# A change to a kernel

A Trainium2 kernel in raw Bass. Each change is traced through the code before it is run; then its result is given, and at the end why.

## The inputs

From the reference program:

~~~python
kernel_name = 'mk_early_fusion_d1_tok_img768_r4_ad33c6'
~~~

The reference program's inputs, by name, type and shape:

~~~text
x: float32 [4, 3, 64, 64]
txt: float32 [4, 128, 192]
L0_tok_W0: float32 [64, 48]
L0_tok_b0: float32 [64]
L0_tok_W1: float32 [64, 192]
L0_tok_b1: float32 [64]
L0_tok_W2: float32 [64, 768]
L0_tok_b2: float32 [64]
L0_tok_Wf: float32 [192, 192]
L0_tok_bf: float32 [192]
L0_tok_idx0: int32 [4096]
L0_tok_idx1: int32 [1024]
L0_tok_idx2: int32 [256]
L0_attn_in_proj_w: float32 [384, 192]
L0_attn_conv_w: float32 [192, 1, 4]
L0_attn_conv_b: float32 [192]
L0_attn_dt_w: float32 [192, 192]
L0_attn_dt_b: float32 [192]
L0_attn_B_w: float32 [16, 192]
L0_attn_C_w: float32 [16, 192]
L0_attn_A_log: float32 [192, 16]
L0_attn_D_param: float32 [192]
L0_attn_out_w: float32 [192, 192]
L0_attn_ln_g: float32 [192]
L0_attn_ln_b: float32 [192]
L0_ffn_Wr: float32 [8, 192]
L0_ffn_Wi: float32 [8, 768, 192]
L0_ffn_bi: float32 [8, 768]
L0_ffn_Wo: float32 [8, 192, 768]
L0_ffn_bo: float32 [8, 192]
~~~

## The kernel

This version passes the check below. Parts that the changes do not touch are left out, as marked.

~~~python
from contextlib import ExitStack
import concourse.bass as bass
import numpy as np
from concourse import mybir
F32 = mybir.dt.float32
BF16 = mybir.dt.bfloat16
I32 = mybir.dt.int32
U32 = mybir.dt.uint32
ALU = mybir.AluOpType
ACT = mybir.ActivationFunctionType
AX_X = mybir.AxisListType.X
P = 128
NB = 4
C = 192
CB = C - P
NJ = 3
L = NJ * P
NT = NJ * NB
EMB = 64
GROUP = 16
# ... lines 21 to 23 left out
S = 16
K = 4
U = 2 * L
E = 8
# ... lines 28 to 34 left out
CHUNK = P + K - 1
# ... lines 36 to 52 left out
C_ROW = C_ID + P
C_NEG = C_ROW + 2 * S
# ... lines 55 to 60 left out
C_LOG = C_EPS + 1
N_CST = C_LOG + len(LOG1P_PAIRS)
# ... lines 63 to 68 left out
H_W, H_CB, H_DTB, H_D, H_A = 0, 4, 5, 6, 7
# ... lines 70 to 73 left out
    for pair in range(2):
        for part in range(3):
# ... lines 76 to 97 left out
def interpolation(n_in, copies):
    pos = np.clip((np.arange(N_IMG) + 0.5) * (n_in / N_IMG) - 0.5, 0, n_in - 1)
    lo = np.floor(pos).astype(int)
    hi = np.minimum(lo + 1, n_in - 1)
# ... lines 102 to 108 left out
def build(nc, d, out):
    with ExitStack() as ctx:
        def sb(name, shape, dt=F32):
            return ctx.enter_context(nc.sbuf_tensor(name, shape, dt))
        def sem(name):
            return ctx.enter_context(nc.semaphore(name))
        cst = sb("cst", [P, N_CST])
# ... lines 116 to 118 left out
        b12 = sb("b12", [P, 1])
        warm_act = sb("warm_act", [P, 1])
        b0 = sb("b0", [EMB, 1])
        ip_a = sb("ip_a", [P, 2 * C])
        ip_b = sb("ip_b", [P, 2 * C])
# ... lines 124 to 126 left out
        wr = sb("wr", [P, 2, E])
        gb_c = sb("gb_c", [P, 2, 2])
        w_rt = sb("w_rt", [P, 2, 2 * E])
        w_b = sb("w_b", [P, 2, E])
        w_two = sb("w_two", [P, 2, 2 * E])
        g_sum = sb("g_sum", [P, E])
        b_sum = sb("b_sum", [P, E])
# ... lines 134 to 146 left out
        xt_a = sb("xt_a", [P, NB * P])
        xt_b = sb("xt_b", [P, 2 * P])
# ... lines 149 to 151 left out
        b_parts = sb("b_parts", [P, 2, L], BF16)
# ... lines 153 to 172 left out
        def early(parts, n):
            nonlocal taken
            taken += n
            assert taken <= (E - LATE) * W_E
            return w_all[0:parts, taken - n:taken]
        g0 = early(P, G0 * 12).rearrange("p (d r) -> p d r", d=G0)
        g1 = early(P, G1 * 48).rearrange("p (d r) -> p d r", d=G1)
# ... lines 180 to 189 stand in the diff
        w2T = early(PATCH[2], GROUP * EMB).rearrange("p (k e) -> p k e", k=GROUP)
        w0T = early(PATCH[0] * GROUP, EMB)
        w1T = early(96, 2 * EMB).rearrange("p (k e) -> p k e", k=2)
        wf_hi = early(P, C)
        wf_lo = early(EMB + 1, C)
        owt_a = early(P, C)
        owt_b = early(CB, C)
        ones_p = early(P, P)
# ... lines 198 to 204 left out
        hcs = [scan_buffer(6 * P) for _ in range(2)]
        c_sb = [scan_buffer(6 * P) for _ in range(RING)]
        squares = [scan_buffer(6 * CHUNK) for _ in LOG1P_PAIRS]
        rest = scan_buffer(2 * CHUNK)
        bc_rows = scan_buffer(2 * CHUNK)
# ... lines 210 to 253 left out
        ps = ctx.enter_context(nc.psum_tensor("ps", [P, 8, 512], F32))
# ... lines 255 to 266 left out
        ld_mix = sem("ld_mix")
        ld_exp = sem("ld_exp")
        gath12 = sem("gath12")
# ... lines 270 to 275 stand in the diff
        patch_sb = sem("patch_sb")
        fine_ps = sem("fine_ps")
        fine_sb = sem("fine_sb")
        fused_ps = sem("fused_ps")
        fused_sb = sem("fused_sb")
# ... lines 281 to 287 left out
        xn_ready = sem("xn_ready")
        xt_ps = sem("xt_ps")
        xt_ready = sem("xt_ready")
        x_ps = sem("x_ps")
        x_out = sem("x_out")
        z_ps = sem("z_ps")
        z_ready = sem("z_ready")
# ... lines 295 to 298 left out
        bc_copied = sem("bc_copied")
        bc_stored = sem("bc_stored")
        split_step = sem("split_step")
        abs_rdy = sem("abs_ready")
        linear_rdy = sem("linear_ready")
# ... lines 304 to 331 left out
        ones_set = sem("ones_set")
        w_sum_ps = sem("w_sum_ps")
        owt_ps = sem("owt_ps")
        owt_rdy = sem("owt_rdy")
        w_rt_step = sem("w_rt_step")
        rows_ps = sem("rows_ps")
        rows_rdy = sem("rows_rdy")
# ... lines 339 to 361 left out
        down_ps = sem("down_ps")
        y_rdy = sem("y_rdy")
        y_sent = sem("y_sent")
        sum_set = sem("sum_set")
        out_st = sem("out_st")
        N_TOK, N_IN, N_MIX = 11, 3, 12
# ... lines 368 to 374 stand in the diff
            return at % 6 == 5
        def pool_drives(at):
            return (at + 1) // 6
        def vector_drives(at):
            return at + 1 - pool_drives(at)
        def run_of(t3, n):
            lo, hi = RUNS[n]
            return (t3[:, 0:NB, lo:hi].rearrange("p (b k) n -> p b k n", b=2), t3[:, NB:6, lo:hi])
# ... lines 383 to 390 left out
        def x_high(n):
            return (3, 0) if n < 2 else (5, 256)
        def xt_bank(n):
# ... lines 394 to 399 stand in the diff
            return (0, 1, 2) if jt == 0 else (5, 4, 4)
        def six(b):
            return ps[:, b:b + 2, :].rearrange("p b n -> p (b n)")[:, 256:1024].rearrange("p (q n) -> p q n", q=6)
# ... lines 403 to 439 left out
        def _(sp):
# ... lines 441 to 460 left out
            def store_bc(n):
                sp.wait_ge(bc_copied, n + 1)
                lo, hi = RUNS[n]
# ... lines 464 to 540 left out
        def _(pool):
            pool.wait_ge(ld_idx, 16)
            def gather(dst, table, col, signal):
                pool.indirect_dma_start(dst, None, d[table], bass.IndirectOffsetOnAxis(
                    ap=gidx[:, col:col + 1].bitcast(U32), axis=0)).then_inc(signal, 16)
            for n in range(G2):
                gather(g2[:, n, :], "pix2", G0 + G1 + n, gath12)
            for n in range(G1):
# ... lines 549 to 554 stand in the diff
                nc.gpsimd.tensor_tensor(h_tok[:, JS[n], :, :], h_tok[:, JS[n], :, :],
                                        ln_gb[:, 1:2, :].to_broadcast([P, NB, C]), ALU.add).then_inc(hb_rdy, 1)
            def inserted_work(n, s):
                if n == 0:
                    if s == 4:
                        pool.wait_ge(xn_ready, 3)
                    elif s == 7:
                        pool.wait_ge(conv_step, 8 * 3)
                    elif s == 11:
                        pool.wait_ge(split_step, 5 * 3)
# ... lines 565 to 596 left out
            for i in range(MT):
# ... lines 598 to 606 left out
                pool.indirect_dma_start(sum_dram, bass.IndirectOffsetOnAxis(
                    ap=tok_row[:, i:i + 1].bitcast(U32), axis=0), y_out[:, i % 2, :], None,
                    compute_op=ALU.add).then_inc(y_sent, 16)
        @block.tensor
        def _(pe):
            def coarse_transposes():
                pe.wait_ge(rearr, 1)
                for b in range(NB):
                    mm = nc.tensor.transpose(ps[0:96, 0, P * b:P * b + P], r1[:, 96 * b:96 * b + 96], ident)
                mm.then_inc(coarse_ps, 1)
                for n in range(G2):
# ... lines 618 to 653 stand in the diff
                for o, ch in ((ps[:, 5, 0:E], slice(0, P)), (ps[0:CB, 5, E:2 * E], slice(P, C)),
                              (ps[CB:P, 5, E:2 * E], slice(P, C))):
                    nc.tensor.matmul(o, owt_a[:, ch], w_rt[:, 0, E:2 * E], start=True, stop=False)
                    mm = nc.tensor.matmul(o, owt_b[:, ch], w_rt[0:CB, 1, E:2 * E], start=False, stop=True)
                mm.then_inc(mixed_ps, 1)
            def coarse_levels():
                pe.wait_ge(ld_tok, 16 * N_TOK)
                pe.wait_ge(coarse_sb, 3)
                for kh in range(2):
                    nc.tensor.matmul(ps[0:EMB, 0, 0:256], w1T[:, kh, :], t1[:, 256 * kh:256 * kh + 256],
                                     start=(kh == 0), stop=(kh == 1))
                for k in range(GROUP):
                    mm = nc.tensor.matmul(ps[EMB:2 * EMB, 1, 0:64], w2T[:, k, :], t2[:, 64 * k:64 * k + 64],
                                          start=(k == 0), stop=(k == GROUP - 1))
# ... lines 668 to 679 stand in the diff
                pe.wait_ge(rearr, 2 + jt)
                if jt:
                    pe.wait_ge(abs_rdy, 4)
                    pe.wait_ge(linear_rdy, 4)
                for b in range(NB):
                    mm = nc.tensor.transpose(ps[0:48, patch_bank(jt)[0], P * b:P * b + P],
                                             r0[:, 48 * (NB * jt + b):48 * (NB * jt + b) + 48], ident)
                mm.then_inc(patch_ps, 1)
# ... lines 688 to 694 stand in the diff
                pe.wait_ge(coarse_sb, 7)
                if jt == 0:
                    pe.wait_ge(abs_rdy, 2)
                    pe.wait_ge(linear_rdy, 2)
                    pe.wait_ge(bc_copied, 1)
# ... lines 700 to 702 left out
                for h in range(2):
                    nc.tensor.matmul(ps[:, patch_bank(jt)[2] + h, 0:2 * C], i12[:, P * jt:P * jt + P],
                                     z12[:, 2 * C * h:2 * C * h + 2 * C], start=True, stop=False, skip_group_check=True)
            def fused_tokens(jt):
                pe.wait_ge(fine_sb, jt + 1)
                for b in range(NB):
                    mm = nc.tensor.matmul(ps[:, patch_bank(jt)[2] + b // 2, C * (b % 2):C * (b % 2) + C],
# ... lines 710 to 722 stand in the diff
                    for pair in range(2):
                        hb = CB * pair
                        mm = nc.tensor.matmul(ps[hb:hb + CB, b64, P * i:P * i + P], xn[:, j, 2 * pair + i, P:C], ident,
                                              start=True, stop=True)
                mm.then_inc(xt_ps, 1)
# ... lines 728 to 747 stand in the diff
                if n == 1:
                    pe.wait_ge(abs_rdy, 2)
                    pe.wait_ge(linear_rdy, 2)
                low_done, done = project(0, n, [ps[:, 4 + pair, 0:256] for pair in range(2)], *x_high(n))
                low_done.then_inc(x_ps, 1)
# ... lines 753 to 755 left out
            def u_rows(pair, n):
                hb, t = 64 * pair, slice(*RUNS[n])
# ... lines 758 to 760 left out
            def dt_low(n):
# ... lines 762 to 766 left out
                for pair in range(2):
                    hb = 64 * pair
                    mm = nc.tensor.matmul(o[pair], dw[hb:hb + 64, 1, 0:P], u_rows(pair, n)[1],
                                          start=False, stop=True, skip_group_check=True)
                mm.then_inc(dt_ps, 1)
            def dt_high_and_bc(n):
                bank = (3, 2) if n < 2 else (4, 5)
                if n == 1:
                    pe.wait_ge(fused_sb, 1)
                if n == 2:
# ... lines 777 to 783 stand in the diff
                                         start=True, stop=False, skip_group_check=True)
                    for pair in range(2):
                        hb = 64 * pair
                        mm = nc.tensor.matmul(two(ps[hb:hb + 64, bank[k], 0:2 * width(n)]), w[k][1][hb:hb + 64],
                                              u_rows(pair, n)[1], start=False, stop=True, skip_group_check=True)
                    mm.then_inc(dt_ps if k == 0 else bc_ps, 1)
            def keep_warm(n, bank):
                for _ in range(n):
                    nc.tensor.matmul(ps[:, bank, 0:256], ident, cst[:, 0:256], start=True, stop=True)
            pe.wait_ge(ld_cst, 16)
            keep_warm(WARM["input weights"], 0)
            norm_transposes(0)
# ... lines 796 to 812 stand in the diff
            keep_warm(1, 7)
# ... lines 814 to 820 stand in the diff
            pe.wait_ge(x_out, 4)
            dt_low(1)
# ... lines 823 to 828 stand in the diff
                if by_pool(at):
                    return
# ... lines 831 to 834 left out
                if s == 0:
                    pe.wait_ge(split_step, 5 * min(n + 2, 3))
                o, b = inner(wide(p)), chunk(b_parts, n)
# ... lines 838 to 841 left out
            def skip_term(n):
                if n == 0:
                    pe.wait_ge(diag_rdy, 1)
                    pe.wait_ge(z_ready, 2)
# ... lines 846 to 881 left out
            def out_projection(j, i):
# ... lines 883 to 887 left out
                for b in (i, 2 + i):
                    hb = 64 * (b // 2)
# ... lines 890 to 902 left out
            for at in range(STEPS):
                n, s = at // S, at % S
                spread_b(at)
                if n == 0:
                    if s == 1:
                        filler(4)
                        fine_level(1)
                    elif s == 2:
# ... lines 911 to 916 stand in the diff
                        x_projection(2)
                    elif s == 8:
                        pe.wait_ge(x_out, 6)
                        token_rows(2, 4, 0)
                        z_projection(2, 4)
                    elif s == 10:
                        pe.wait_ge(z_ready, 3)
# ... lines 924 to 1041 left out
        def _(act):
            def coarse_order():
                act.wait_ge(gath12, 16 * (G2 + G1))
                nc.scalar.activation(r1.rearrange("p (b d c) -> p d b c", b=NB, d=G1),
                                     g1.rearrange("p d (b c) -> p d b c", b=NB), ACT.Copy).then_inc(rearr, 1)
            def load_table(func):
                nc.scalar.activation(warm_act[:, :], cst[:, C_EPS:C_EPS + 1], func)
            def coarse_transposed():
                act.wait_ge(coarse_ps, 1)
                nc.scalar.activation(t1.rearrange("p (k b t) -> p b k t", k=2, b=NB),
                                     ps[0:96, 0, :].rearrange("p (b k t) -> p b k t", b=NB, k=2), ACT.Copy)\
                    .then_inc(coarse_sb, 1)
                act.wait_ge(coarse_ps, 2)
                for n in range(G2):
                    nc.scalar.activation(t2[:, 512 * n:512 * n + 512].rearrange("p (k b t) -> p b k t", k=8, b=NB),
                                         ps[0:48, 1 + n, :].rearrange("p (b k t) -> p b k t", b=NB, k=8), ACT.Copy)\
                        .then_inc(coarse_sb, 1)
# ... lines 1059 to 1066 stand in the diff
                    nc.scalar.activation(z12[:, 2 * C * h:2 * C * h + 2 * C], ps[0:80, 6 + h, 0:2 * C], ACT.Copy)\
# ... lines 1068 to 1087 stand in the diff
                    .then_inc(mixed_rdy, 1)
            def patch_order(jt):
                act.wait_ge(gath0[jt], 16 * GROUP)
                nc.scalar.activation(
                    r0[:, 192 * jt:192 * jt + 192].rearrange("p (b k c) -> p k b c", b=NB, k=GROUP),
                    g0[:, GROUP * jt:GROUP * jt + GROUP, :].rearrange("p k (b c) -> p k b c", b=NB),
                    ACT.Copy).then_inc(rearr, 1)
            def patches_transposed(jt):
                act.wait_ge(patch_ps, jt + 1)
                nc.scalar.activation(t0[:, 512 * jt:512 * jt + 512], ps[0:48, patch_bank(jt)[0], :], ACT.Copy).then_inc(patch_sb, 1)
            def fine_level(jt):
                act.wait_ge(fine_ps, jt + 1)
                if jt:
                    act.wait_ge(fused_ps, jt)
                nc.scalar.activation(ycat_lo[0:EMB, :], ps[0:EMB, patch_bank(jt)[1], :], ACT.Identity,
                                     bias=b0[:, 0:1]).then_inc(fine_sb, 1)
            def fused_tokens(jt):
                act.wait_ge(fused_ps, jt + 1)
                o = patch_bank(jt)[2]
                if jt == 0:
# ... lines 1108 to 1110 left out
                    nc.scalar.activation(h_tok[:, jt, 0:2, :].rearrange("p b c -> p (b c)"), ps[:, o, 0:2 * C], ACT.Copy)\
                        .then_inc(fused_sb, 1)
                    return
                nc.scalar.activation(h_tok[:, jt, :, :].rearrange("p (h b) c -> p h (b c)", h=2), ps[:, o:o + 2, 0:2 * C],
                                     ACT.Copy).then_inc(fused_sb, 1)
            def deviation(n):
                norm, j = NORMS[n]
                act.wait_ge(mean_rdy, n + 1)
                t = slice(NB * j, NB * j + NB)
                nc.scalar.activation(std[:, norm, t], mv[:, norm, t, 1], ACT.Sqrt, bias=cst[:, C_EPS:C_EPS + 1])\
# ... lines 1121 to 1131 stand in the diff
                b, at = x_high(n)
                act.wait_ge(x_ps, 2 * n + (2 if n == 2 else 1))
                nc.scalar.activation(x3[:, 0:NB, t].rearrange("p (b k) n -> p b k n", b=2),
                                     ps[:, 4:6, 0:256].rearrange("p b (k n) -> p b k n", k=2), ACT.Copy).then_inc(x_out, 1)
                act.wait_ge(x_ps, 2 * n + 2)
                nc.scalar.activation(x3[:, NB:6, t], ps[:, b, at:at + 256].rearrange("p (k n) -> p k n", k=2),
                                     ACT.Copy).then_inc(x_out, 1)
            def gate_of(n, bank):
                act.wait_ge(z_ps, n + 1)
                nc.scalar.activation(chunk(z3, JS[n]), six(bank), ACT.Silu).then_inc(z_ready, 1)
            def convolved_part(n, g):
                act.wait_ge(conv_step, 8 * n + K * (g + 1))
                nc.scalar.activation(run_of(u3, n)[g], run_of(y3, n)[g], ACT.Silu,
                                     bias=chan[:, g, H_CB:H_CB + 1]).then_inc(u_ready, 1)
# ... lines 1146 to 1148 left out
            def absolute(n, g):
                act.wait_ge(dt_ps, 2 * n + g + 1)
                nc.scalar.activation(run_of(dt3, n)[g], dt_bank(n)[g], ACT.Abs,
                                     bias=chan[:, g, H_DTB:H_DTB + 1]).then_inc(abs_rdy, 1)
            def linear(n, g):
                nc.scalar.activation(run_of(dtu3, n)[g], dt_bank(n)[g], ACT.Relu,
                                     bias=chan[:, g, H_DTB:H_DTB + 1]).then_inc(linear_rdy, 1)
            def b_and_c_rows(n):
                act.wait_ge(bc_ps, n + 1)
                if n:
                    act.wait_ge(split_step, 5 * n)
                    act.wait_ge(bc_stored, 32 * n)
                nc.scalar.activation(bc_rows[:, 0:2 * width(n)], bc_bank(n), ACT.Copy).then_inc(bc_copied, 1)
            def exponential(n):
                act.wait_ge(abs_rdy, 2 * n + 2)
                e = dt3[:, :, RUNS[n][0]:RUNS[n][1]]
                nc.scalar.activation(e, e, ACT.Exp, scale=-1.0).then_inc(exp_rdy, 1)
            def squares_of(n, start=0, stop=len(LOG1P_PAIRS)):
                act.wait_ge(exp_rdy, n + 1)
                if n:
                    act.wait_ge(log_step, 4 * n)
                for i in range(start, stop):
                    nc.scalar.activation(packed(squares[i], n, 6), dt3[:, :, RUNS[n][0]:RUNS[n][1]], ACT.Square,
                                         bias=cst[:, C_LOG + i:C_LOG + i + 1]).then_inc(square_rdy, 1)
            act.wait_ge(ld_cst, 16)
            load_table(ACT.Sqrt)
# ... lines 1175 to 1202 stand in the diff
            deviation(1)
            transposed(1)
            load_table(ACT.Silu)
            x_of(1)
            convolved_part(1, 0)
            gate_of(1, 6)
# ... lines 1209 to 1219 stand in the diff
                n, s = at // S, at % S
                if s == 0 or s == 1:
                    act.wait_ge(dt_rdy, min(n + 2, 3))
                if by_pool(at):
                    act.wait_ge(scanned, at - 1)
                    o = inner(wide(at % 2))
                    if n:
                        lead = segments(wide(at % 2))
                        nc.scalar.activation(lead[:, :, 1:2], lead[:, :, 0:1], ACT.Copy)
# ... lines 1229 to 1252 left out
            def router_rows(j):
                act.wait_ge(shift_rdy, j + 1)
                for t in range(NB * j, NB * j + NB):
                    ins = nc.scalar.activation(xf[:, t, 0:C], h_tok[:, j, t - NB * j, :], ACT.Identity,
                                               bias=shift[:, t:t + 1], scale=rstd[:, 2, t:t + 1])
                ins.then_inc(xf_rdy, 1)
# ... lines 1259 to 1262 left out
            for at in range(STEPS):
# ... lines 1264 to 1272 left out
                if n == 0:
                    if s == 0:
                        fine_level(1)
                    elif s == 3:
# ... lines 1277 to 1283 stand in the diff
                    elif s == 8:
                        act.wait_ge(z_ps, 3)
                        token_rows(2, 4, 0)
# ... lines 1287 to 1321 left out
            def hidden(i, p):
# ... lines 1323 to 1325 left out
                for f in range(FC):
                    ins = nc.scalar.activation(hid[p][:, P * f:P * f + P],
                                               ps[:, 2 + 2 * p + f // 3, P * (f % 3):P * (f % 3) + P],
                                               ACT.Gelu, bias=w_now[p][:, W_BI + f:W_BI + f + 1])
                ins.then_inc(hid_rdy, 1)
            hidden(0, 0)
            def expert_tile(i, q):
# ... lines 1333 to 1339 left out
                nc.scalar.activation(y_out[:, p, :], ps[:, 6 + p, 0:C], ACT.Copy,
                                     scale=gate_q[:, q:q + 1]).then_inc(y_rdy, 1)
            expert_loop(act, expert_tile)
        @block.vector
# ... lines 1344 to 1349 stand in the diff
            def scan_constants():
                rows = cst[:, C_ROW:C_ROW + 2 * S].rearrange("p (u s) -> p u s", u=2)
                v.tensor_copy(pick[:, 0:2, :, :].rearrange("p u s c -> p (u s) c"),
                              cst[:, C_ROW:C_ROW + 2 * S].rearrange("p (n o) -> p n o", o=1)
                              .to_broadcast([P, 2 * S, P])).then_inc(dve_set, 1)
                for half in range(2):
                    v.tensor_copy(pick[:, 2, :, 64 * half:64 * half + 64],
                                  rows[:, half, :].rearrange("p (s o) -> p s o", o=1).to_broadcast([P, S, 64]))\
                        .then_inc(dve_set, 1)
                v.memset(ones_e[:, :], 1.0).then_inc(dve_set, 1)
                for r in range(RING):
                    ins = v.memset(segments(decay[:, r, :])[:, :, 0:2], 0.0)
                ins.then_inc(dve_set, 1)
            groups = 0
            inverses = 0
            def means(src, first=0):
                nonlocal groups
                norm, j = NORMS[groups]
                for b in range(first, NB):
                    ins = v.bn_stats(stats[:, b, :], src[b])
                ins.then_inc(ln_step, 1)
                groups += 1
                dve.wait_ge(ln_step, groups - groups // (3 + 2 * NJ - 1))
                for b in range(NB):
                    ins = v.bn_aggr(mv[:, norm, NB * j + b, :], stats[:, b, :])
                ins.then_inc(mean_rdy, 1)
# ... lines 1376 to 1384 left out
            def normalise(norm, dst, src, t):
                return v.tensor_scalar(dst, src, mv[:, norm, t, 0:1], rstd[:, norm, t:t + 1], ALU.subtract, ALU.mult)
            def router_weights():
                def wide_e(a):
# ... lines 1389 to 1395 stand in the diff
                v.tensor_tensor(w_rt[:, :, E:2 * E], w_rt[:, :, 0:E], wide_e(gb_c[:, :, 0]), ALU.mult).then_inc(w_rt_step, 1)
                v.tensor_tensor(w_b[:, :, :], w_rt[:, :, 0:E], wide_e(gb_c[:, :, 1]), ALU.mult).then_inc(w_rt_step, 1)
                v.memset(w_two[:, :, :], 0.0).then_inc(w_rt_step, 1)
                dve.wait_ge(w_rt_step, 4)
                for half in range(2):
                    rows = slice(CB * half, CB * half + CB)
                    v.tensor_copy(w_two[rows, half, :], w_rt[rows, 1, :]).then_inc(w_rt_step, 1)
            def input_scores():
                dve.wait_ge(rows_rdy, NJ)
                v.tensor_tensor(p1[:, :, :], p1[:, :, :], std[:, 0, :].rearrange("p (t o) -> p t o", o=1)
                                .to_broadcast([P, NT, E]), ALU.mult).then_inc(p1_step, 1)
                dve.wait_ge(p1_step, 1)
                v.tensor_tensor(p1[:, :, :], p1[:, :, :], b_sum[:, :].rearrange("p (o e) -> p o e", o=1)
                                .to_broadcast([P, NT, E]), ALU.add).then_inc(p1_step, 1)
            def input_means(n):
                if n == 1:
                    dve.wait_ge(fused_ps, 1)
                    o = patch_bank(0)[2]
                    rows = [ps[:, o + b // 2, C * (b % 2):C * (b % 2) + C] for b in range(NB)]
                    for b in range(2):
                        ins = v.bn_stats(stats[:, b, :], rows[b])
                    ins.then_inc(low_stats, 1)
# ... lines 1418 to 1422 left out
                else:
                    dve.wait_ge(fused_sb, n)
                means([h_tok[:, JS[n], b, :] for b in range(NB)])
            def input_norm(n):
                j = JS[n]
# ... lines 1428 to 1433 stand in the diff
                v.tensor_scalar(run_of(dtu3, n)[g], dt_bank(n)[g], chan[:, g, H_DTB:H_DTB + 1], 0.0,
                                ALU.add, ALU.max).then_inc(linear_rdy, 1)
            def convolution(n):
                lo, hi = RUNS[n]
                for g, q in ((0, slice(0, NB)), (1, slice(NB, 6))):
                    at = 8 * n + K * g
                    dve.wait_ge(x_out, 2 * n + g + 1)
                    y = y3[:, q, lo:hi]
                    v.tensor_scalar(y, x3[:, q, lo + K - 1:hi + K - 1], chan[:, g, H_W + K - 1:H_W + K], None,
                                    ALU.mult).then_inc(conv_step, 1)
                    for k in range(K - 1):
                        dve.wait_ge(conv_step, at + k + 1)
                        v.scalar_tensor_tensor(y, x3[:, q, lo + k:hi + k], chan[:, g, H_W + k:H_W + k + 1], y,
                                               ALU.mult, ALU.add).then_inc(conv_step, 1)
            def split(n):
                lo, hi = RUNS[n]
                part = b_parts[:, :, lo:hi]
                rows, low = packed(bc_rows, n, 2), packed(rest, n, 2)
                dve.wait_ge(bc_copied, n + 1)
                v.tensor_copy(part, rows).then_inc(split_step, 1)
                dve.wait_ge(split_step, 5 * n + 1)
                v.scalar_tensor_tensor(low, part, cst[:, C_NEG:C_NEG + 1], rows, ALU.mult, ALU.add).then_inc(split_step, 1)
                dve.wait_ge(split_step, 5 * n + 2)
                v.tensor_copy(part, low).then_inc(split_step, 1)
                dve.wait_ge(split_step, 5 * n + 3)
                v.scalar_tensor_tensor(low, part, cst[:, C_NEG + 1:C_NEG + 2], low, ALU.mult, ALU.add)\
                    .then_inc(split_step, 1)
                dve.wait_ge(split_step, 5 * n + 4)
                v.tensor_copy(part, low).then_inc(split_step, 1)
            def softplus(n):
                lo, hi = RUNS[n]
# ... lines 1465 to 1472 left out
                dve.wait_ge(linear_rdy, 2 * n + 2)
                v.scalar_tensor_tensor(e, poly, LOG1P_SCALE, dtu, ALU.mult, ALU.add).then_inc(dt_rdy, 1)
                dve.wait_ge(dt_rdy, n + 1)
                v.tensor_tensor(dtu, e, u3[:, :, lo:hi], ALU.mult).then_inc(dtu_rdy, 1)
# ... lines 1477 to 1485 left out
            split(0)
            softplus(0)
            dve.wait_ge(a_exp, 1)
            v.tensor_scalar(a_neg[:, :, :], a_neg[:, :, :], -1.0, None, ALU.mult).then_inc(a_exp, 1)
            input_means(1)
            dve.wait_ge(fused_sb, 1)
            input_norm(1)
            dve.wait_ge(xt_ps, 4)
# ... lines 1494 to 1500 stand in the diff
            v.memset(segments(wide(1))[:, :, 0:2], 0.0).then_inc(lead_set, 1)
            softplus(1)
            def state_step(at):
                n, p = at // S, at % 2
                if at % S == 0:
                    dve.wait_ge(dtu_rdy, min(n + 2, 3))
# ... lines 1507 to 1511 left out
                else:
                    dve.wait_ge(b_wide, vector_drives(at))
                    v.tensor_tensor(inner(wide(p)), chunk(dtu3, n), inner(wide(p)), ALU.mult).then_inc(driven, 1)
# ... lines 1515 to 1521 left out
                v.tensor_tensor_scan(states[p], fade, drive, 0.0, ALU.mult, ALU.add).then_inc(scanned, 1)
# ... lines 1523 to 1535 left out
            def residual(j):
                dve.wait_ge(attn_ps, j + 1)
                means([attn_rows(j, b)[:, 0:C] for b in range(NB)])
                for b in range(NB):
                    ins = normed_rows(j, b)
# ... lines 1541 to 1554 left out
            def new_h(j):
                for b in range(NB):
                    t = NB * j + b
                    ins = v.scalar_tensor_tensor(h_tok[:, j, b, :], rr(b), rstd[:, 1, t:t + 1], h_tok[:, j, b, :],
# ... lines 1559 to 1567 left out
            def largest(j):
                for t in range(NB * j, NB * j + NB):
                    ins = v.max(top_v[:, t, :], logit[:, t, :])
                ins.then_inc(top_step, 1)
                dve.wait_ge(top_step, 2 * j + 1)
            def its_experts(j):
                for t in range(NB * j, NB * j + NB):
                    ins = v.max_index(top_i[:, t, :], top_v[:, t, :], logit[:, t, :])
# ... lines 1576 to 1820 left out
~~~

## The check

Each version is built for the chip and then run in the instruction-level simulator with its race detector on. The run must end, and the outputs must be finite and agree with the reference within bounds. A version can fail by a data race, a semaphore race, a deadlock, NaN or inf, wrong values, a read of memory that it has not written, or a refusal by the build. The simulator fills memory that was never written with NaN and refuses most reads of bytes that still belong to an earlier tile.

## Change 1, to the kernel above

~~~diff
--- before.py
+++ after.py
@@ -180,10 +180,12 @@
         g2 = early(P, G2 * 192).rearrange("p (d r) -> p d r", d=G2)
         r0 = early(P, 384)
         r1 = early(P, 384)
+        xt0_a = early(P, NB * P)
+        xt0_b = early(P, 2 * P)
         t0 = early(48, 1024)
         t1 = early(96, 512)
         t2 = early(48, 1024)
-        y12t = early(P, NB * 64)
+        y12t = early(P, NB * 80).rearrange("p (b t) -> p b t", b=NB)
         i12 = early(80, N_IMG)
         z12 = early(80, NB * C)
         ycat_lo = early(EMB + 1, NB * P)
@@ -270,6 +272,8 @@
         gath0 = [sem("gath0_0"), sem("gath0_1")]
         dve_set = sem("dve_set")
         rearr = sem("rearr")
+        rest_step = sem("rest_step")
+        half_normed = sem("half_normed")
         coarse_ps = sem("coarse_ps")
         coarse_sb = sem("coarse_sb")
         patch_ps = sem("patch_ps")
@@ -368,7 +372,7 @@
         JS = [2, 0, 1]
         RUNS = [(2 * P + K - 1, L), (0, P), (P, 2 * P + K - 1)]
         NORMS = [(0, 2), (0, 0), (0, 1), (1, 0), (2, 0), (1, 1), (2, 1), (1, 2), (2, 2)]
-        WARM = {"input weights": 10, "coarse levels": 2, "fine patches": 2, "patches": 7, "normed rows": 7, "convolution": 2,
+        WARM = {"input weights": 10, "coarse levels": 2, "gathered": 2, "normed rows": 7, "convolution": 1,
                 "first step": 10, "last rows": 11, "slots": 20, "bias rows": 1, "first tile": 4}
         STEPS = NJ * S
         def by_pool(at):
@@ -394,6 +398,8 @@
             return (7, 6) if n < 2 else (4, 5)
         def bc_bank(n):
             return ps[:, 2 if n < 2 else 5, 0:2 * width(n)]
+        def normed_t(n):
+            return (xt0_a, xt0_b) if n == 0 else (xt_a, xt_b)
         def packed(t, n, a):
             return t[:, 0:a * width(n)].rearrange("p (a n) -> p a n", a=a)
         def patch_bank(jt):
@@ -549,6 +555,25 @@
                 gather(g1[:, n, :], "pix1", G0 + n, gath12)
             for n in range(G0):
                 gather(g0[:, n, :], "pix0", n, gath0[n // GROUP])
+            def split(n):
+                lo, hi = RUNS[n]
+                part = b_parts[:, :, lo:hi]
+                rows, low = packed(bc_rows, n, 2), packed(rest, n, 2)
+                pool.wait_ge(bc_copied, n + 1)
+                nc.gpsimd.tensor_copy(part, rows).then_inc(split_step, 1)
+                pool.wait_ge(split_step, 5 * n + 1)
+                nc.gpsimd.tensor_scalar(low, part, cst[:, C_NEG:C_NEG + 1], None, ALU.mult).then_inc(rest_step, 1)
+                pool.wait_ge(rest_step, 1)
+                nc.gpsimd.tensor_tensor(low, low, rows, ALU.add).then_inc(split_step, 1)
+                pool.wait_ge(split_step, 5 * n + 2)
+                nc.gpsimd.tensor_copy(part, low).then_inc(split_step, 1)
+                pool.wait_ge(split_step, 5 * n + 3)
+                nc.gpsimd.tensor_scalar(rows, part, cst[:, C_NEG + 1:C_NEG + 2], None, ALU.mult).then_inc(rest_step, 1)
+                pool.wait_ge(rest_step, 2)
+                nc.gpsimd.tensor_tensor(low, low, rows, ALU.add).then_inc(split_step, 1)
+                pool.wait_ge(split_step, 5 * n + 4)
+                nc.gpsimd.tensor_copy(part, low).then_inc(split_step, 1)
+            split(1)
             pool.wait_ge(ld_mix, 16 * N_MIX)
             def add_shift(n):
                 pool.wait_ge(xn_ready, n + 1)
@@ -618,36 +643,36 @@
                     for b in range(NB):
                         mm = nc.tensor.transpose(ps[0:48, 1 + n, P * b:P * b + P], g2[:, n, 48 * b:48 * b + 48], ident)
                 mm.then_inc(coarse_ps, 1)
-            def router_weights():
+            def router_sums():
                 pe.wait_ge(ld_mix, 16 * N_MIX)
                 pe.wait_ge(ones_set, 1)
-                pe.wait_ge(z_ready, 1)
-                nc.tensor.matmul(ps[:, 6, 0:E], ones_p, wr[:, 0, :], start=True, stop=False)
-                nc.tensor.matmul(ps[:, 6, 0:E], ones_p[0:CB, :], wr[0:CB, 1, :], start=False, stop=True)\
+                pe.wait_ge(x_out, 2)
+                nc.tensor.matmul(ps[:, 5, 0:E], ones_p, wr[:, 0, :], start=True, stop=False)
+                nc.tensor.matmul(ps[:, 5, 0:E], ones_p[0:CB, :], wr[0:CB, 1, :], start=False, stop=True)\
                     .then_inc(w_sum_ps, 1)
+            def out_weights_transposed():
+                pe.wait_ge(fused_sb, 2)
                 for at, c in ((0, slice(0, P)), (256, slice(P, C))):
-                    o = ps[0:c.stop - c.start, 7, at:at + C]
+                    o = ps[0:c.stop - c.start, 5, at:at + C]
                     nc.tensor.matmul(o[:, 0:P], ow[:, 0, c], ident, start=True, stop=True)
                     mm = nc.tensor.matmul(o[:, P:C], ow[0:CB, 1, c], ident[0:CB, 0:CB], start=True, stop=True)
                 mm.then_inc(owt_ps, 1)
+            def weight_sums():
+                for at, lo, hi in ((128, w_rt[:, 0, E:2 * E], w_rt[0:CB, 1, E:2 * E]),
+                                   (128 + E, w_b[:, 0, :], w_b[0:CB, 1, :])):
+                    nc.tensor.matmul(ps[:, 4, at:at + E], ones_p, lo, start=True, stop=False)
+                    nc.tensor.matmul(ps[:, 4, at:at + E], ones_p[0:CB, :], hi, start=False, stop=True)
             def token_rows(n, bank, at):
+                low, high = normed_t(n)
                 for i in range(2):
                     o = ps[:, bank, at + 4 * E * i:at + 4 * E * i + 4 * E]
                     for half in range(2):
                         b = 2 * half + i
-                        nc.tensor.matmul(o[:, 2 * E * half:2 * E * half + 2 * E], xt_a[:, P * b:P * b + P], w_rt[:, 0, :],
+                        nc.tensor.matmul(o[:, 2 * E * half:2 * E * half + 2 * E], low[:, P * b:P * b + P], w_rt[:, 0, :],
                                          start=(half == 0), stop=False, skip_group_check=True)
-                    mm = nc.tensor.matmul(o, xt_b[:, P * i:P * i + P], w_two[:, :, :].rearrange("p h e -> p (h e)"),
+                    mm = nc.tensor.matmul(o, high[:, P * i:P * i + P], w_two[:, :, :].rearrange("p h e -> p (h e)"),
                                           start=False, stop=True, skip_group_check=True)
                 mm.then_inc(rows_ps, 1)
-            def first_rows():
-                pe.wait_ge(w_rt_step, 6)
-                pe.wait_ge(abs_rdy, 1)
-                pe.wait_ge(linear_rdy, 1)
-                for at, lo, hi in ((0, w_rt[:, 0, E:2 * E], w_rt[0:CB, 1, E:2 * E]), (E, w_b[:, 0, :], w_b[0:CB, 1, :])):
-                    nc.tensor.matmul(ps[:, 5, at:at + E], ones_p, lo, start=True, stop=False)
-                    nc.tensor.matmul(ps[:, 5, at:at + E], ones_p[0:CB, :], hi, start=False, stop=True)
-                token_rows(0, 5, 64)
             def mixed_weights():
                 attn_free(0)
                 pe.wait_ge(owt_rdy, 1)
@@ -668,12 +693,10 @@
                 mm.then_inc(coarse_ps, 1)
             def coarse_rows():
                 pe.wait_ge(coarse_sb, 5)
-                pe.wait_ge(w_rt_step, 1)
-                pe.wait_ge(owt_rdy, 1)
+                pe.wait_ge(ones_set, 1)
+                pe.wait_ge(z_ready, 1)
                 for b in range(NB):
-                    o = ps[:, 6 + b // 2, C * (b % 2):C * (b % 2) + C]
-                    nc.tensor.matmul(o[0:64, :], y12t[0:64, 64 * b:64 * b + 64], wf_hi[0:64, :], start=True, stop=True)
-                    mm = nc.tensor.matmul(o[64:80, :], y12t[64:128, 16 * b:16 * b + 16], wf_hi[64:128, :],
+                    mm = nc.tensor.matmul(ps[0:80, 6 + b // 2, C * (b % 2):C * (b % 2) + C], y12t[:, b, :], wf_hi,
                                           start=True, stop=True)
                 mm.then_inc(coarse_ps, 1)
             def patch_transposes(jt):
@@ -688,7 +711,7 @@
             def fine_level(jt):
                 pe.wait_ge(patch_sb, jt + 1)
                 if jt:
-                    pe.wait_ge(rows_rdy, 2)
+                    pe.wait_ge(rows_rdy, 1)
                 nc.tensor.matmul(ps[0:EMB, patch_bank(jt)[1], :], w0T, t0[:, 512 * jt:512 * jt + 512],
                                  start=True, stop=True).then_inc(fine_ps, 1)
             def interpolated(jt):
@@ -710,13 +733,16 @@
                                           ycat_lo[:, P * b:P * b + P], wf_lo, start=False, stop=True, skip_group_check=True)
                 mm.then_inc(fused_ps, 1)
             def norm_transposes(n):
-                pe.wait_ge(xn_ready, n + 1)
+                pe.wait_ge(half_normed, n + 1)
                 j, (a, b64) = JS[n], xt_bank(n)
                 if n == 1:
                     pe.wait_ge(coarse_sb, 7)
                 if n == 2:
-                    pe.wait_ge(fused_sb, 2)
+                    pe.wait_ge(owt_rdy, 1)
+                    pe.wait_ge(rows_rdy, 2)
                 for b in range(NB):
+                    if b == 2:
+                        pe.wait_ge(xn_ready, n + 1)
                     mm = nc.tensor.transpose(ps[:, a, P * b:P * b + P], xn[:, j, b, 0:P], ident)
                 mm.then_inc(xt_ps, 1)
                 for i in range(2):
@@ -728,20 +754,21 @@
             def project(xz, n, out_low, high_bank, at):
                 pe.wait_ge(xt_ready, 2 * n + 2)
                 low, high = slice(C * xz, C * xz + P), slice(C * xz + P, C * xz + C)
+                x_a, x_b = normed_t(n)
                 out_high = [ps[CB * pair:CB * pair + CB, high_bank, at:at + 256] for pair in range(2)]
                 for pair in range(2):
-                    nc.tensor.matmul(out_low[pair], ip_a[:, low], xt_a[:, 256 * pair:256 * pair + 256],
+                    nc.tensor.matmul(out_low[pair], ip_a[:, low], x_a[:, 256 * pair:256 * pair + 256],
                                      start=True, stop=False, skip_group_check=True)
                 for pair in range(2):
                     hb = CB * pair
-                    low_done = nc.tensor.matmul(out_low[pair], ip_b[hb:hb + CB, low], xt_b[hb:hb + CB, :],
+                    low_done = nc.tensor.matmul(out_low[pair], ip_b[hb:hb + CB, low], x_b[hb:hb + CB, :],
                                                 start=False, stop=True, skip_group_check=True)
                 for pair in range(2):
-                    nc.tensor.matmul(out_high[pair], ip_a[:, high], xt_a[:, 256 * pair:256 * pair + 256],
+                    nc.tensor.matmul(out_high[pair], ip_a[:, high], x_a[:, 256 * pair:256 * pair + 256],
                                      start=at == 0, stop=False, skip_group_check=True)
                 for pair in range(2):
                     hb = CB * pair
-                    mm = nc.tensor.matmul(out_high[pair], ip_b[hb:hb + CB, high], xt_b[hb:hb + CB, :],
+                    mm = nc.tensor.matmul(out_high[pair], ip_b[hb:hb + CB, high], x_b[hb:hb + CB, :],
                                           start=False, stop=True, skip_group_check=True)
                 return low_done, mm
             def x_projection(n):
@@ -777,7 +804,7 @@
                     pe.wait_ge(abs_rdy, 5)
                     pe.wait_ge(linear_rdy, 5)
                 w = ((dw[:, 0, P:C], dw[:, 1, P:C]), (bc[:, 0, :], bc[:, 1, :]))
-                for k in (1, 0):
+                for k in (0, 1) if n == 1 else (1, 0):
                     for pair in range(2):
                         hb = 64 * pair
                         nc.tensor.matmul(two(ps[hb:hb + 64, bank[k], 0:2 * width(n)]), w[k][0], u_rows(pair, n)[0],
@@ -796,17 +823,18 @@
             pe.wait_ge(ld_in, 16 * N_IN)
             x_projection(0)
             z_projection(0, 6)
+            router_sums()
             coarse_transposes()
-            router_weights()
+            keep_warm(WARM["coarse levels"], 3)
             coarse_levels()
-            pe.wait_ge(x_out, 2)
+            pe.wait_ge(w_rt_step, 1)
             dt_low(0)
             dt_high_and_bc(0)
             coarse_rows()
-            keep_warm(WARM["fine patches"], 0)
-            first_rows()
             interpolated(0)
-            keep_warm(WARM["patches"], 7)
+            for landed in range(GROUP // 2, GROUP):
+                pe.wait_ge(gath0[0], 16 * landed)
+                keep_warm(WARM["gathered"], 5)
             patch_transposes(0)
             keep_warm(1, 7)
             fine_level(0)
@@ -814,7 +842,6 @@
             fused_tokens(0)
             keep_warm(WARM["normed rows"], 0)
             norm_transposes(1)
-            pe.wait_ge(rows_rdy, 1)
             x_projection(1)
             z_projection(1, 6)
             keep_warm(WARM["convolution"], 0)
@@ -823,6 +850,7 @@
             dt_high_and_bc(1)
             pe.wait_ge(abs_rdy, 3)
             pe.wait_ge(linear_rdy, 3)
+            weight_sums()
             token_rows(1, 4, 0)
             def spread_b(at):
                 n, s, p = at // S, at % S, at % 2
@@ -911,6 +939,10 @@
                         interpolated(1)
                     elif s == 3:
                         fused_tokens(1)
+                    elif s == 4:
+                        out_weights_transposed()
+                    elif s == 5:
+                        token_rows(0, 4, 64)
                     elif s == 6:
                         norm_transposes(2)
                     elif s == 7:
@@ -1059,8 +1091,8 @@
             def coarse_levels():
                 act.wait_ge(ld_tok, 16 * N_TOK)
                 act.wait_ge(coarse_ps, 3)
-                nc.scalar.activation(y12t[0:64, :], ps[0:EMB, 0, 0:256], ACT.Identity, bias=b12[0:64, 0:1]).then_inc(coarse_sb, 1)
-                nc.scalar.activation(y12t[64:128, 0:64], ps[EMB:2 * EMB, 1, 0:64], ACT.Identity, bias=b12[64:128, 0:1]).then_inc(coarse_sb, 1)
+                nc.scalar.activation(y12t[0:64, :, 0:64], ps[0:EMB, 0, 0:256].rearrange("p (b t) -> p b t", b=NB), ACT.Identity, bias=b12[0:64, 0:1]).then_inc(coarse_sb, 1)
+                nc.scalar.activation(y12t[64:128, :, 64:80], ps[EMB:2 * EMB, 1, 0:64].rearrange("p (b t) -> p b t", b=NB), ACT.Identity, bias=b12[64:128, 0:1]).then_inc(coarse_sb, 1)
             def coarse_rows():
                 act.wait_ge(coarse_ps, 4)
                 for h in range(2):
@@ -1068,20 +1100,19 @@
                         .then_inc(coarse_sb, 1)
             def out_weights_transposed():
                 act.wait_ge(owt_ps, 1)
-                nc.scalar.activation(owt_a, ps[:, 7, 0:C], ACT.Copy)
-                nc.scalar.activation(owt_b, ps[0:CB, 7, 256:256 + C], ACT.Copy).then_inc(owt_rdy, 1)
+                nc.scalar.activation(owt_a, ps[:, 5, 0:C], ACT.Copy)
+                nc.scalar.activation(owt_b, ps[0:CB, 5, 256:256 + C], ACT.Copy).then_inc(owt_rdy, 1)
             def token_rows(n, bank, at):
-                act.wait_ge(rows_ps, n + 1)
+                act.wait_ge(rows_ps, (2, 1, 3)[n])
                 o = ps[:, bank, at:at + 2 * E * NB].rearrange("p (i h e) -> p h i e", i=2, h=2)
                 nc.scalar.activation(p1[:, NB * JS[n]:NB * JS[n] + NB, :].rearrange("p (h i) e -> p h i e", h=2),
                                      o[:, :, :, 0:E], ACT.Copy)
                 nc.scalar.activation(xn[:, JS[n], :, C:C + E].rearrange("p (h i) e -> p h i e", h=2), o[:, :, :, E:2 * E],
                                      ACT.Copy).then_inc(rows_rdy, 1)
-            def first_rows():
+            def weight_sums():
                 act.wait_ge(rows_ps, 1)
-                nc.scalar.activation(g_sum[:, :], ps[:, 5, 0:E], ACT.Copy, scale=-1.0)
-                nc.scalar.activation(b_sum[:, :], ps[:, 5, E:2 * E], ACT.Copy)
-                token_rows(0, 5, 64)
+                nc.scalar.activation(g_sum[:, :], ps[:, 4, 128:128 + E], ACT.Copy, scale=-1.0)
+                nc.scalar.activation(b_sum[:, :], ps[:, 4, 128 + E:128 + 2 * E], ACT.Copy)
             def mixed_weights():
                 act.wait_ge(mixed_ps, 1)
                 nc.scalar.activation(ow[:, :, C:C + E], ps[:, 5, 0:2 * E].rearrange("p (k e) -> p k e", k=2), ACT.Copy)\
@@ -1121,11 +1152,12 @@
                     .then_inc(std_rdy, 1)
             def transposed(n):
                 a, b64 = xt_bank(n)
+                low, high = normed_t(n)
                 act.wait_ge(xt_ps, 2 * n + 1)
-                nc.scalar.activation(xt_a[:, :], ps[:, a, :], ACT.Copy).then_inc(xt_ready, 1)
+                nc.scalar.activation(low[:, :], ps[:, a, :], ACT.Copy).then_inc(xt_ready, 1)
                 if n != 1:
                     act.wait_ge(xt_ps, 2 * n + 2)
-                    nc.scalar.activation(xt_b[:, :], ps[:, b64, 0:2 * P], ACT.Copy).then_inc(xt_ready, 1)
+                    nc.scalar.activation(high[:, :], ps[:, b64, 0:2 * P], ACT.Copy).then_inc(xt_ready, 1)
             def x_of(n):
                 j = JS[n]
                 t = slice(K - 1 + P * j, K - 1 + P * j + P)
@@ -1175,28 +1207,25 @@
             deviation(0)
             transposed(0)
             x_of(0)
+            load_table(ACT.Silu)
             coarse_order()
             gate_of(0, 6)
             coarse_transposed()
             act.wait_ge(ld_tok, 16 * N_TOK)
             convolved(0)
-            out_weights_transposed()
             coarse_levels()
             absolute(0, 0)
             absolute(0, 1)
             b_and_c_rows(0)
+            coarse_rows()
             exponential(0)
             nc.scalar.activation(a_neg[:, :, :], chan[:, :, H_A:H_A + S], ACT.Exp).then_inc(a_exp, 1)
-            squares_of(0, 0, 1)
-            coarse_rows()
-            squares_of(0, 1, 3)
-            first_rows()
-            patch_order(0)
-            squares_of(0, 3, 4)
-            patches_transposed(0)
+            squares_of(0)
             for g in range(2):
                 ins = nc.scalar.activation(diag[:, g, :], ident, ACT.Copy, scale=chan[:, g, H_D:H_D + 1])
             ins.then_inc(diag_rdy, 1)
+            patch_order(0)
+            patches_transposed(0)
             fine_level(0)
             load_table(ACT.Sqrt)
             fused_tokens(0)
@@ -1209,11 +1238,12 @@
             convolved_part(1, 1)
             load_table(ACT.Exp)
             absolute(1, 0)
-            b_and_c_rows(1)
             absolute(1, 1)
             exponential(1)
+            b_and_c_rows(1)
             squares_of(1)
             patch_order(1)
+            weight_sums()
             token_rows(1, 4, 0)
             act.wait_ge(a_exp, 2)
             def decay_of(at):
@@ -1277,7 +1307,9 @@
                         fused_tokens(1)
                     elif s == 4:
                         deviation(2)
+                        out_weights_transposed()
                     elif s == 5:
+                        token_rows(0, 4, 64)
                         transposed(2)
                     elif s == 6:
                         x_of(2)
@@ -1344,6 +1376,8 @@
         def _(dve):
             v = nc.vector
             dve.wait_ge(ld_cst, 16)
+            v.memset(y12t[0:64, :, 64:80], 0.0)
+            v.memset(y12t[64:128, :, 0:64], 0.0)
             v.memset(ones_p, 1.0).then_inc(ones_set, 1)
             v.memset(ycat_lo[EMB:EMB + 1, :], 1.0).then_inc(dve_set, 1)
             v.memset(x3[:, :, 0:K - 1], 0.0).then_inc(dve_set, 1)
@@ -1389,7 +1423,7 @@
                     return a.rearrange("p (k o) -> p k o", o=1).to_broadcast([P, 2, E])
                 dve.wait_ge(ld_mix, 16 * N_MIX)
                 dve.wait_ge(w_sum_ps, 1)
-                v.scalar_tensor_tensor(w_rt[:, :, 0:E], ps[:, 6, 0:E].rearrange("p (o e) -> p o e", o=1)
+                v.scalar_tensor_tensor(w_rt[:, :, 0:E], ps[:, 5, 0:E].rearrange("p (o e) -> p o e", o=1)
                                        .to_broadcast([P, 2, E]), -1.0 / C, wr[:, :, :], ALU.mult, ALU.add)\
                     .then_inc(w_rt_step, 1)
                 dve.wait_ge(w_rt_step, 1)
@@ -1428,6 +1462,8 @@
                 inverse()
                 for b in range(NB):
                     ins = normalise(0, xn[:, j, b, 0:C], h_tok[:, j, b, :], NB * j + b)
+                    if b == 1:
+                        ins.then_inc(half_normed, 1)
                 ins.then_inc(xn_ready, 1)
             def linear(n, g):
                 dve.wait_ge(abs_rdy, 2 * n + g + 1)
@@ -1494,7 +1530,6 @@
             v.tensor_copy(xt_b[:, :], ps[:, xt_bank(1)[1], 0:2 * P]).then_inc(xt_ready, 1)
             convolution(1)
             linear(1, 0)
-            split(1)
             linear(1, 1)
             v.memset(segments(wide(0))[:, :, 0:2], 0.0)
             dve.wait_ge(linear_rdy, 4)
~~~

### Trace

1. The diff, hunk by hunk.
 - w_all: adds `xt0_a` (512 columns) and `xt0_b` (256); `y12t` becomes [P, 4, 80].
 - Semaphores `rest_step` and `half_normed`; WARM counts; `normed_t(n)`.
 - Pool: a new `split` and a call `split(1)`, touching `bc_rows`, `rest`, `b_parts`, `split_step`, `rest_step`, `bc_copied`.
 - PE: `router_sums` (bank 5), `out_weights_transposed` (bank 5), `weight_sums` (bank 4, columns 128 to 143), `token_rows` and `project` through `normed_t`. `first_rows` is removed.
 - PE: `coarse_rows` is one matmul per b; `fine_level` waits `rows_rdy` 1; `norm_transposes` waits `half_normed`; `dt_high_and_bc` changes k order; the call order changes.
 - ACT: matching moves. `token_rows` waits `(2, 1, 3)[n]`, and `b_and_c_rows(1)` comes after `exponential(1)`.
 - DVE: two `y12t` memsets, the bank 5 read, the `half_normed` increment, and `split(1)` removed.

2. Space. The new early columns are 512 + 256 + 64 = 832. The assert's limit `(E - LATE) * W_E` rests on lines left out, so no total can be formed.

3. `y12t`. Who writes columns 64:80 of partitions 0:64, and 0:64 of partitions 64:128? The two DVE memsets do, ahead of `v.memset(ones_p, 1.0).then_inc(ones_set, 1)`. ACT writes the complementary blocks with `coarse_sb` 4 and 5. PE `coarse_rows` waits `coarse_sb` 5 and `ones_set` 1. DVE is strict FIFO by the Trainium skill's TensorE page, so the increment from the third memset follows the other two. With zeros off the blocks, the K=128 product equals the two old products. Closed.

4. `router_sums`. It writes `ps[:, 5, 0:E]` after `x_out` 2, by which time ACT has emptied banks 4 and 5 of x for n=0. DVE then reads bank 5 into `w_rt` and increments `w_rt_step`; PE waits `w_rt_step` 1 before `dt_low(0)`. Could that wait stop PE for ever? `router_weights` needs `ld_mix` and `w_sum_ps`, both available earlier. Its call stands in DVE lines left out; whether something before it needs `dt_ps` cannot be read here, so nothing is concluded.

5. `weight_sums` has lost `w_rt_step` 6. Are `w_rt`, `w_b` and `w_two` complete by then? PE has just passed `linear_rdy` 3, whose third increment comes from DVE `linear(1, 0)`. That stands behind `input_means(1)` on DVE, whereas the old `first_rows` needed the weights before `fused_ps` 1; so `router_weights` precedes it in the queue. Closed by FIFO order.

6. `token_rows` counts. PE order is n=1, then n=0 at s=5, then n=2 at s=8. ACT waits 1, 2, 3 for those, so every value is met once. `rows_rdy` goes 1, 2, 3. `fine_level(1)` waits 1, given by n=1 before the step loop. `norm_transposes(2)` waits 2, given at s=5 by ACT before `transposed(2)`. Bank 4 at columns 64:128 is written after `fused_sb` 2, so the fused rows have left it. Closed.

7. `out_weights_transposed` writes bank 5 after `fused_sb` 2. ACT copies it at s=4 and increments `owt_rdy`; PE waits for that in `norm_transposes(2)`. Closed.

8. `half_normed` is incremented once per `input_norm`, at b=1, before PE reads b 0 and 1. PE waits `xn_ready` at b=2. Closed.

9. Pool `split(1)`: the counts. `pool.wait_ge(bc_copied, 2)` is met by ACT `b_and_c_rows(1)`, which itself waits `split_step` 5. So the five DVE increments of `split(0)` precede Pool's first one. Pool then raises it to 6, 7, 8, 9, 10 and waits 6, 7, 8, 9. `rest_step` goes 1, 2 and is used in one call. No semaphore is ambiguous. `rest` was last used by `split(0)`, which is finished. Operands are SBUF only, so Pool may touch them.

10. Pool `split(1)`: the data. The old DVE split read `rows` and wrote only `part` and `low`. The new one needs a second temporary and takes it from the source: `nc.gpsimd.tensor_scalar(rows, part, cst[:, C_NEG + 1:C_NEG + 2], None, ALU.mult)`. Here `rows = packed(bc_rows, n, 2)`, that is `bc_rows[:, 0:256]` for n=1, with RUNS[1] = (0, 128), on all 128 partitions. Who else uses those bytes? ACT wrote them before `bc_copied` 2. On the sync queue, `store_bc(1)` does `sp.wait_ge(bc_copied, n + 1)`, so it starts on the same value 2. ACT's guard before rewriting the buffer is `act.wait_ge(bc_stored, 32 * n)`, which marks the store as a reader of `bc_rows`, finished only when `bc_stored` reaches 64 for n=1.

11. Does anything hold Pool's write until `bc_stored` is 64? The waits in front of it in `split(1)` are `bc_copied` 2, `split_step` 6, 7, 8 and `rest_step` 1. The `split_step` increments from 6 to 10 and all those of `rest_step` are Pool's own. `bc_copied` 2 implies `bc_stored` 32 only, the stores of n=0. The DMA for n=1 and Pool's overwrite both descend from `bc_copied` 2 and have no edge between them. The store's descriptor lines are left out, but the write spans every partition and all 256 columns of the chunk, so any part of it that the store reads is covered. The Trainium skill's DMA page says that only the full completion increment tells when a DMA is done; Pool never waits for it.

12. Weighing. The remaining changes close where their lines are printed. The unordered pair on `bc_rows`, a DMA read against Pool's in-place scratch write, exists on every schedule, whichever lands first, and the race detector is on. If the store were late, wrong B and C rows would follow, but the race should be met first. The unseen place of `router_weights` on DVE leaves a smaller chance of a stall. The forecast is a data race.

Verdict before the run: it fails with a data race (chance of passing: 9 in 100).

### Result

The version failed with a semaphore race.

~~~text
SemaphoreRace: PE (I-1153) waits for semaphore $107 gath0_0 >= 128, which can be met by Pool (I-397) (incremented it to 16), Pool (I-400) (incremented it to 32), Pool (I-403) (incremented it to 48), Pool (I-406) (incremented it to 64), Pool (I-409) (incremented it to 80), Pool (I-412) (incremented it to 96), Pool (I-415) (incremented it to 112), Pool (I-418) (incremented it to 128) and also by Pool (I-421) (incremented it to 144), Pool (I-424) (incremented it to 160), Pool (I-427) (incremented it to 176), Pool (I-430) (incremented it to 192), Pool (I-433) (incremented it to 208), Pool (I-436) (incremented it to 224), Pool (I-439) (incremented it to 240), Pool (I-442) (incremented it to 256): on hardware the wait may pass after either.
~~~

## Trying a fix

PE waits for `gath0_0` >= 128, the first turn of `for landed in range(GROUP // 2, GROUP)`. Pool starts sixteen gathers on `gath0[0]`, each adding 16, to 256. They are in flight together, so gathers nine to sixteen (144 to 256) are ordered neither after this wait nor after the eight it counts. Waits 144 to 240 repeat the slip; only 256 is unambiguous, as in `patch_order(0)`, which feeds `patch_transposes(0)` through `rearr`. The waits only pace filler, so the repair drops them and keeps all sixteen filler matmuls; a semaphore per gather would cost fifteen more. The fault of trace steps 10 and 11 stays behind it: the scratch write to `rows` needs another home. `part` serves, since the last copy rewrites all of it.

~~~diff
--- before.py
+++ after.py
@@ -569,7 +569,7 @@
                 nc.gpsimd.tensor_copy(part, low).then_inc(split_step, 1)
                 pool.wait_ge(split_step, 5 * n + 3)
-                nc.gpsimd.tensor_scalar(rows, part, cst[:, C_NEG + 1:C_NEG + 2], None, ALU.mult).then_inc(rest_step, 1)
+                nc.gpsimd.tensor_scalar(part, part, cst[:, C_NEG + 1:C_NEG + 2], None, ALU.mult).then_inc(rest_step, 1)
                 pool.wait_ge(rest_step, 2)
-                nc.gpsimd.tensor_tensor(low, low, rows, ALU.add).then_inc(split_step, 1)
+                nc.gpsimd.tensor_tensor(low, low, part, ALU.add).then_inc(split_step, 1)
                 pool.wait_ge(split_step, 5 * n + 4)
                 nc.gpsimd.tensor_copy(part, low).then_inc(split_step, 1)
@@ -833,7 +833,5 @@
             coarse_rows()
             interpolated(0)
-            for landed in range(GROUP // 2, GROUP):
-                pe.wait_ge(gath0[0], 16 * landed)
-                keep_warm(WARM["gathered"], 5)
+            keep_warm(WARM["gathered"] * (GROUP // 2), 5)
             patch_transposes(0)
             keep_warm(1, 7)
~~~

No wait on a partial `gath0_0` count remains, and `interpolated(0)` has already waited for bank 5's dt readers. Pool now only reads `bc_rows`, so the store may overlap it. Scaling `part` in place is exact if the `C_NEG` columns hold 0 or -1, which is likely, and `split_step` and `rest_step` keep their counts. The risks are the add of BF16 to F32 on Pool, and another fault in left-out lines behind the first; a pass is somewhat likelier than not. Chance of passing: 66 in 100.

The patched version failed with a data race.

~~~text
PsumBankConflict: PSUM bank conflict (core 0): DVE WRITE(ps) and the earlier Activation READ(ps) both use PSUM bank 2, partitions 0-31, and nothing orders them: the earlier instruction is Activation instruction #48 and engine DVE is only synchronized with Activation instructions through #46. Two engines may not access one 2048-byte PSUM bank within the same 32-partition quadrant at the same time, reads included and whether or not their bytes overlap (here partitions 0-127 on Activation and 0-127 on DVE): the bank is one single-ported RAM per partition and the hardware does not arbitrate. On trn2 the NEFF runs to completion and NRT reports TRAINIUM_NC_ERROR_TYPE_PSUM_COLLISION (NRT_EXEC_COMPLETED_WITH_ERR, code 1004), a colliding read can return corrupted data and a colliding Activation or DVE write is mostly dropped; measured for every pairing of a PE write, an Activation read or write and a DVE read or write in one block, clean across quadrants and across banks. Order the two with a semaphore wait, or put them on different banks. (neuron-cc's scheduler fences such pairs, in a pass c
~~~

### A second try, on top of the first

The `gath0_0` race is gone; a fault that it hid shows. The message, cut near its end, says that DVE writes PSUM bank 2 with Activation's read, #48, unordered: DVE is synchronized through #46 only. ACT now runs `absolute(1, 1)`, `exponential(1)`, `b_and_c_rows(1)`, which fit #46, #47, #48; the last reads `bc_bank(1)`, bank 2. DVE's `linear(1, 1)` waits `abs_rdy` 4, reaching #46. The write is likely `v.memset(segments(wide(1))...)`; the layout of `wide` is left out. Before the change, DVE's `split(1)` waited `bc_copied` 2 ahead of it. Moving `split(1)` to Pool took that wait away, and moving `b_and_c_rows(1)` behind `absolute(1, 1)` removed the cover of `abs_rdy`. The repair gives DVE back only the wait, leaving both moves.

~~~diff
--- before.py
+++ after.py
@@ -1530,4 +1530,5 @@
             linear(1, 0)
             linear(1, 1)
+            dve.wait_ge(bc_copied, 2)
             v.memset(segments(wide(0))[:, :, 0:2], 0.0)
             dve.wait_ge(linear_rdy, 4)
~~~

`bc_copied` reaches 2 when ACT's bank 2 read completes, so the memset follows it. No cycle appears: that read needs `bc_ps` 2, `split_step` 5, `bc_stored` 32 and `abs_rdy` 4, none of them given by DVE after this wait. The third increment needs `split_step` 10, and no copy before it shares the value. What remains is the step loop, where bank 4 and 5 work was moved beside left-out lines; a pass is somewhat likelier than not. Chance of passing: 66 in 100.

The patched version passed the check.

The pass bears out both causes: no partial `gath0_0` count is awaited any more, and DVE's memset follows ACT's bank 2 read; nothing ran on a chip. The added wait cures the bank 2 conflict at the price of the overlap of that memset with the copy. Dropping the `gath0_0` waits removes the ambiguous counts and gives up filler paced by gathers; no data rested on those waits. Scaling `part` in place was never tested alone. Exactness there, the banks of `wide` and "bank 5's dt readers" rest on guesses at left-out lines.

## Why change 1 failed

An increment is safe for a wait if it is ordered after the wait or after the increments counted; the later gathers were neither. A partial count therefore does not tell which of the gathers in flight have landed. Before the change, the printed waits on these gathers were ACT's, for `16 * GROUP`.

For this wait only the checker objects: it gates `keep_warm`, which reads `ident` and `cst` and no gathered byte. An early pass would only move dummy matmuls in time.

The second fault has its rule in the Trainium skill's PSUM page: two engines on one bank and quadrant need an order, whatever bytes they touch. The old `split(1)` on DVE supplied it in passing, and so did the wait for `abs_rdy` 4 while ACT ran `b_and_c_rows(1)` ahead of `absolute(1, 1)`.

The trace in hindsight. No step visited the loop. Step 1 folded it into "WARM counts" and "the call order changes", so its values were never set beside Pool's sixteen increments, and step 9 recounted only the semaphores of `split`. Step 12's claim that the remaining changes close where their lines are printed fails for this loop.

Step 1 also listed "`split(1)` removed" on DVE, and step 9 checked its new home, but no step asked what its wait for `bc_copied` 2 had ordered behind it. Step 1 also noted that `b_and_c_rows(1)` now comes after `exponential(1)`, and no step asked which waits on `abs_rdy` had covered its read before. That omission hid the bank 2 conflict, which only the first try's run showed.

Steps 10 and 11 named a third fault, Pool's overwrite of `bc_rows` with no wait on `bc_stored`. No message reports it, so it is likely but not shown by a run. The patched version does not have it, since `rows` is only read. Forecasting it as the failure that the run would report was wrong.

To carry over. When a change adds a wait on a semaphore raised by several DMAs in flight, check that every increment the wait does not count is ordered after the wait or after the increments it counts. Where nothing orders the DMAs so, as with these sixteen gathers, only the full total is unambiguous, even where the wait only paces dummy work. When a change moves work to another engine, list what the waits that leave with it had ordered for the lines behind.
